# A change to a kernel

A Trainium2 kernel in Tile. Each change is traced through the code before it is run; then its result is given, and at the end why.

## The inputs

From the reference program:

~~~python
kernel_name = 'mk_pixart_seq_d2_seqx_r4_0e4c78'
~~~

The reference program's inputs, by name, type and shape:

~~~text
x: float32 [4, 512, 256]
cond_1024: float32 [4, 256]
ctx_1024: float32 [4, 64, 256]
mask_BxS2_bf0: bool [4, 64]
L0_xcond_ada_w: float32 [256, 1536]
L0_xcond_ada_b: float32 [1536]
L0_xcond_qkv_w: float32 [256, 768]
L0_xcond_qkv_b: float32 [768]
L0_xcond_sa_proj_w: float32 [256, 256]
L0_xcond_sa_proj_b: float32 [256]
L0_xcond_q_w: float32 [256, 256]
L0_xcond_q_b: float32 [256]
L0_xcond_kv_w: float32 [256, 512]
L0_xcond_kv_b: float32 [512]
L0_xcond_ca_proj_w: float32 [256, 256]
L0_xcond_ca_proj_b: float32 [256]
L0_xcond_fc1_w: float32 [256, 1024]
L0_xcond_fc1_b: float32 [1024]
L0_xcond_fc2_w: float32 [1024, 256]
L0_xcond_fc2_b: float32 [256]
L1_xcond_W_mod: float32 [256, 1536]
L1_xcond_b_mod: float32 [1536]
L1_xcond_W_qkv: float32 [256, 768]
L1_xcond_b_qkv: float32 [768]
L1_xcond_W_proj: float32 [256, 256]
L1_xcond_b_proj: float32 [256]
L1_xcond_W_qc: float32 [256, 256]
L1_xcond_b_qc: float32 [256]
L1_xcond_W_kvc: float32 [256, 512]
L1_xcond_b_kvc: float32 [512]
L1_xcond_W_cproj: float32 [256, 256]
L1_xcond_b_cproj: float32 [256]
L1_xcond_W_mlp1: float32 [256, 1024]
L1_xcond_b_mlp1: float32 [1024]
L1_xcond_W_mlp2: float32 [1024, 256]
L1_xcond_b_mlp2: float32 [256]
~~~

## The kernel

This version passes the check below.

~~~python
from contextlib import ExitStack, nullcontext
import concourse.bass as bass
import concourse.tile as tile
from concourse import mybir
from concourse.masks import make_identity
from concourse._compat import with_exitstack
F32 = mybir.dt.float32
F32R = mybir.dt.float32r
I32 = mybir.dt.int32
AF = mybir.ActivationFunctionType
ALU = mybir.AluOpType
AX = mybir.AxisListType
PSUM = bass.MemoryType.PSUM
B, N, D, S, DF = 4, 512, 256, 64, 1024
NT = N // 128
EPS = 1e-6
SCALE = 0.25
BIG = 1e30
def rowb(ap, n=128):
    return ap.unsqueeze(0).broadcast_to([n, ap.shape[-1]])
def raw(ap):
    return ap.bitcast(F32)
class Stream:
    def __init__(self, gen, ahead=None):
        self.gen, self.used, self.done, self.ahead = gen, 0.0, False, ahead
    def step(self):
        try:
            with self.ahead() if self.ahead else nullcontext():
                self.used += next(self.gen) or 1.0
        except StopIteration:
            self.done = True
def side_by_side(*streams):
    live = [[s, s.used, q, r] for s, q, r in streams if not s.done]
    while live:
        e = min(live, key=lambda e: (e[0].used - e[1]) / (e[2] * e[3]))
        s, start, quota, _ = e
        if s.used - start >= quota - 1e-6:
            live.remove(e)
            continue
        s.step()
        if s.done:
            live.remove(e)
def run(gen):
    for _ in gen:
        pass
@with_exitstack
def tile_pixart2(ctx: ExitStack, tc: tile.TileContext, a: dict, out: bass.AP):
    nc = tc.nc
    pe, dve, act, pool, sp = nc.tensor, nc.vector, nc.scalar, nc.gpsimd, nc.sync
    const = ctx.enter_context(tc.tile_pool(name="const", bufs=1))
    wts = ctx.enter_context(tc.tile_pool(name="wts", bufs=1))
    work = ctx.enter_context(tc.tile_pool(name="work", bufs=2))
    psum = ctx.enter_context(tc.tile_pool(name="psum", bufs=2, space=PSUM))
    dram = ctx.enter_context(tc.tile_pool(name="dram", bufs=2, space=bass.MemoryType.DRAM))
    def bank(name, tag):
        return psum.tile([128, 512], F32, name=name, tag=tag, bufs=2 if tag in ("S", "ST") else 1)
    pv = bank("pv", "pv")
    ident = const.tile([128, 128], F32, name="ident")
    make_identity(nc, ident)
    blk = const.tile([128, 8], F32, name="blk")
    dve.tensor_reduce(blk, ident.rearrange("p (h r) -> p h r", h=8), AX.X, ALU.add)
    mhalf = const.tile([128, 4], F32, name="mhalf")
    pool.memset(mhalf, -0.5)
    x = [const.tile([128, NT, D], F32, name=f"x{b}") for b in range(B)]
    condT = const.tile([128, 2, B], F32, name="condT")
    siluT = const.tile([128, 2, B], F32, name="siluT")
    one1 = const.tile([1, 128], F32R, name="one1")
    keep = const.tile([128, B], F32, name="keep")
    mrow = const.tile([1, B * S], F32R, name="mrow")
    Qs = [const.tile([128, 2, 512], F32R, name=f"Qs{i}") for i in range(NQ)]
    Ks = [const.tile([128, 2, 512], F32R, name=f"Ks{i}") for i in range(NQ)]
    Kd = [dram.tile([128, 2, 2, B * S], F32, name=f"Kd{l}", bufs=1) for l in range(2)]
    Vd = [dram.tile([B, 128, 8, 34], F32, name=f"Vd{l}", bufs=1) for l in range(2)]
    L0 = dict(pre="L0_xcond_", mod="ada_w", modb="ada_b", qkv="qkv_w", qkvb="qkv_b", sp="sa_proj_w", spb="sa_proj_b",
              q="q_w", qb="q_b", kv="kv_w", kvb="kv_b", cp="ca_proj_w", cpb="ca_proj_b",
              f1="fc1_w", f1b="fc1_b", f2="fc2_w", f2b="fc2_b", lnctx=False, mask=True, gelu=AF.Gelu)
    L1 = dict(pre="L1_xcond_", mod="W_mod", modb="b_mod", qkv="W_qkv", qkvb="b_qkv", sp="W_proj", spb="b_proj",
              q="W_qc", qb="b_qc", kv="W_kvc", kvb="b_kvc", cp="W_cproj", cpb="b_cproj",
              f1="W_mlp1", f1b="b_mlp1", f2="W_mlp2", f2b="b_mlp2", lnctx=True, mask=False, gelu=AF.Gelu_apprx_tanh)
    LAY = (L0, L1)
    def inp(l, k):
        return a[LAY[l]["pre"] + LAY[l][k]]
    latest = []
    def split_into(wh, wl, src, ncol, nm, tag):
        nk = wh.shape[1]
        if ncol <= 256:
            pieces = [(slice(c, c + 2), slice(0, ncol)) for c in range(0, nk, 2)]
        else:
            pieces = [(slice(c, c + 1), slice(f, min(ncol, f + 512))) for f in range(0, ncol, 512) for c in range(nk)]
        for i, (cs, fs) in enumerate(pieces):
            shape = [cs.stop - cs.start, fs.stop - fs.start]
            stg = work.tile([128] + shape, F32, name=f"stg{nm}{i}", tag=tag, bufs=TB[tag])
            sp.dma_start(out=stg, in_=src[:, cs, fs])
            dve.tensor_copy(wh[:, cs, fs], stg)
            pool.tensor_tensor(wl[:, cs, fs], stg, raw(wh[:, cs, fs]), ALU.subtract)
            yield
    def load_split(l, key, nk, ncol, tag):
        wh = wts.tile([128, nk, ncol], F32R, name=f"{key}H{l}", tag=f"{key}H")
        wl = wts.tile([128, nk, ncol], F32R, name=f"{key}L{l}", tag=f"{key}L")
        W[l][key] = wh, wl
        yield from split_into(wh, wl, inp(l, key).rearrange("(c p) f -> p c f", p=128), ncol, f"{key}{l}", tag)
    def load_cols(l, key, n):
        t = wts.tile([128, n], F32, name=f"{key}c{l}", tag=f"{key}c")
        sp.dma_start(out=t, in_=inp(l, key).rearrange("(j p) -> p j", p=128))
        return t
    def load_row(l, key, lo, hi):
        t = wts.tile([128, hi - lo], F32, name=f"{key}r{l}", tag=f"{key}r")
        sp.dma_start(out=t, in_=rowb(inp(l, key)[lo:hi]))
        return t
    W = [dict(m={}), dict(m={})]
    def load_qkv(l, tag):
        W[l]["qkvbc"] = load_cols(l, "qkvb", 6)
        W[l]["bv"] = load_row(l, "qkvb", 512, 768)
        yield from load_split(l, "qkv", 2, 768, tag)
    def load_sp(l, tag):
        W[l]["spbr"] = load_row(l, "spb", 0, D)
        yield from load_split(l, "sp", 2, D, tag)
    def load_q(l, tag):
        W[l]["qbc"] = load_cols(l, "qb", 2)
        yield from load_split(l, "q", 2, D, tag)
    def load_cp(l, tag):
        W[l]["cpbr"] = load_row(l, "cpb", 0, D)
        yield from load_split(l, "cp", 2, D, tag)
    def load_f1(l, tag):
        W[l]["f1bc"] = load_cols(l, "f1b", 8)
        yield from load_split(l, "f1", 2, DF, tag)
    def load_f2(l, tag):
        W[l]["f2br"] = load_row(l, "f2b", 0, D)
        yield from load_split(l, "f2", 8, D, tag)
    def prods(out, lhs, rhs, start=True, stop=True):
        n = len(lhs)
        for i, ((lh, ll), (rh, rl)) in enumerate(zip(lhs, rhs)):
            pe.matmul(out=out, lhsT=lh, rhs=rh, start=start and i == 0, stop=False)
            pe.matmul(out=out, lhsT=lh, rhs=rl, start=False, stop=False)
            pe.matmul(out=out, lhsT=ll, rhs=rh, start=False, stop=stop and i == n - 1)
    def tchunks(T, lo, hi):
        return [(T[:, 0, c, lo:hi], T[:, 1, c, lo:hi]) for c in range(2)]
    def wchunks(w, lo, hi):
        return [(w[0][:, c, lo:hi], w[1][:, c, lo:hi]) for c in range(w[0].shape[1])]
    def mod_cols(l, names):
        w = inp(l, "mod").rearrange("(c p) f -> p c f", p=128)
        m = W[l]["m"]
        if "mb" not in m:
            m["mb"] = load_cols(l, "modb", 12)
        mb = m["mb"]
        for name in names:
            i = dict(sh_a=0, s1_a=1, sh_m=3, s1_m=4)[name]
            wt = work.tile([128, 2, 256], F32, name=f"mw{l}{i}", tag="g1", bufs=TB["g1"])
            sp.dma_start(out=wt, in_=w[:, :, i * 256:(i + 1) * 256])
            t = wts.tile([128, 2, B], F32, name=f"{name}{l}", tag=f"{name}{l}")
            ps = bank(f"modp{l}{i}", "h1")
            for j in range(2):
                for c in range(2):
                    pe.matmul(out=ps[:, j * 4:j * 4 + 4], lhsT=wt[:, c, j * 128:(j + 1) * 128], rhs=siluT[:, c, :],
                              start=c == 0, stop=c == 1)
            for j in range(2):
                if name[1] == "1":
                    dve.tensor_scalar(t[:, j, :], ps[:, j * 4:j * 4 + 4], mb[:, 2 * i + j:2 * i + j + 1], 1.0, ALU.add, ALU.add)
                else:
                    dve.tensor_scalar(t[:, j, :], ps[:, j * 4:j * 4 + 4], mb[:, 2 * i + j:2 * i + j + 1], None, ALU.add)
            m[name] = t
            yield
    def mod_rows(l):
        w = inp(l, "mod").rearrange("(c p) f -> p c f", p=128)
        for name, i in (("g_a", 2), ("g_m", 5)):
            wt = work.tile([128, 2, 256], F32, name=f"mw{l}{i}", tag="g1", bufs=TB["g1"])
            sp.dma_start(out=wt, in_=w[:, :, i * 256:(i + 1) * 256])
            ps = bank(f"modp{l}{i}", "h1")
            for c in range(2):
                pe.matmul(out=ps[0:B, 0:256], lhsT=siluT[:, c, :], rhs=wt[:, c, :], start=c == 0, stop=c == 1)
            bt = work.tile([B, 2, 256], F32, name=f"mgb{l}{i}", tag="g1", bufs=TB["g1"])
            sp.dma_start(out=bt[:, 0, :], in_=rowb(inp(l, "modb")[i * 256:(i + 1) * 256], B))
            dve.tensor_tensor(bt[:, 1, :], ps[0:B, 0:256], bt[:, 0, :], ALU.add)
            gd = dram.tile([B, 256], F32, name=f"{name}d{l}", tag=f"{name}d{l}", bufs=1)
            sp.dma_start(out=gd, in_=bt[:, 1, :])
            W[l]["m"][name] = gd
            yield
    def ln_rows(out, xt, n, nm, tg):
        st = work.tile([128, n, 6], F32, name=f"st{nm}", tag="st" + tg)
        mv = work.tile([128, n, 2], F32, name=f"mv{nm}", tag="mv" + tg)
        for t in range(n):
            dve.bn_stats(st[:, t, :], xt[:, t, :])
            dve.bn_aggr(mv[:, t, :], st[:, t, :])
        ve = work.tile([128, n], F32, name=f"ve{nm}", tag="ve" + tg)
        pool.tensor_scalar(ve, mv[:, :, 1], EPS, None, ALU.add)
        rs = work.tile([128, n], F32, name=f"rs{nm}", tag="rs" + tg)
        pool.tensor_tensor(rs, ve, mhalf[:, 0:n], ALU.pow)
        for t in range(n):
            dve.tensor_scalar(out[:, t, :], xt[:, t, :], mv[:, t, 0:1], rs[:, t:t + 1], ALU.subtract, ALU.mult)
    def turn2(ps, rows):
        for c in range(2):
            for t in range(2):
                pe.transpose(ps[:, c * 256 + t * 128:c * 256 + (t + 1) * 128], rows[:, t, c * 128:(c + 1) * 128], ident)
        return ps.rearrange("p (c n) -> p c n", c=2)
    def parts(H, L, y, lo=pool):
        dve.tensor_copy(H, y)
        lo.tensor_tensor(L, y, raw(H), ALU.subtract)
    def modulated(T, at, pt, b, sh, s1, nm, tag, lo=pool):
        y = work.tile([128, 2, 256], F32, name=f"y{nm}", tag=tag, bufs=TB[tag])
        for c in range(2):
            act.activation(y[:, c, :], pt[:, c, :], AF.Identity, bias=sh[:, c, b:b + 1], scale=s1[:, c, b:b + 1])
        parts(T[:, 0, :, at:at + 256], T[:, 1, :, at:at + 256], y, lo)
    class Job:
        pass
    def pre(job, tags=("mq",), lo=pool):
        nb = [0]
        def pbank(name):
            nb[0] += 1
            return bank(name, tags[nb[0] % len(tags)])
        l, b, nm = job.l, job.b, f"a{job.n}"
        m = W[l]["m"]
        w, bc = W[l]["qkv"], W[l]["qkvbc"]
        T = work.tile([128, 2, 2, 512], F32R, name=f"T{nm}", tag="T", bufs=1)
        for hf in range(2):
            xn = work.tile([128, 2, D], F32, name=f"xn{nm}{hf}", tag="xp", bufs=TB["xp"])
            ln_rows(xn, x[b][:, 2 * hf:2 * hf + 2, :], 2, f"{nm}{hf}", "p")
            yield 1
            pt = turn2(pbank(f"lnp{nm}{hf}"), xn)
            modulated(T, hf * 256, pt, b, m["sh_a"], m["s1_a"], f"{nm}{hf}", "xp", lo)
            yield 1
        job.qd = dram.tile([256, 3, 512], F32R, name=f"qd{job.n}", tag="qd", bufs=2)
        job.kd = dram.tile([256, 3, 512], F32R, name=f"kd{job.n}", tag="kd", bufs=2)
        Tc = tchunks(T, 0, 512)
        for j in range(2):
            for k, dst in ((0, job.qd), (2, job.kd)):
                un = f"{'qk'[k // 2]}{nm}{j}"
                ps = pbank(f"pr{un}")
                prods(ps, wchunks(w, (k + j) * 128, (k + j + 1) * 128), Tc)
                y = work.tile([128, 512], F32, name=f"y{un}", tag="xp", bufs=TB["xp"])
                act.activation(y, ps, AF.Identity, bias=bc[:, k + j:k + j + 1])
                cmp = work.tile([128, 2, 512], F32R, name=f"cmp{un}", tag="cmp", bufs=NC)
                parts(cmp[:, 0, :], cmp[:, 1, :], y, lo)
                put_rows(dst, cmp, j, k == 0)
                yield 6
        for t2 in range(2):
            ps = pbank(f"vp{nm}{t2}")
            for i in range(2):
                t = 2 * t2 + i
                prods(ps[:, i * 256:(i + 1) * 256], tchunks(T, t * 128, (t + 1) * 128), wchunks(w, 512, 768))
            for i in range(2):
                v = work.tile([128, 16, 17], F32, name=f"V{nm}{2 * t2 + i}", tag="V", bufs=8)
                pool.memset(v[:, :, 16:17], 1.0)
                r = lambda ap: ap.rearrange("p (h d) -> p h d", d=16)
                dve.tensor_tensor(v[:, :, 0:16], r(ps[:, i * 256:(i + 1) * 256]), r(W[l]["bv"]), ALU.add)
                job.V.append(v)
            yield 6
    def put_rows(dst, cmp, j, is_q):
        d = dst[128 * j:128 * j + 128]
        if is_q:
            sp.dma_start(out=raw(d[:, 0:2, :]), in_=raw(cmp))
            sp.dma_start(out=raw(d[:, 2, :]), in_=raw(cmp[:, 0, :]))
        else:
            sp.dma_start(out=raw(d[:, 0:2, :]), in_=raw(cmp[:, 0, :]).unsqueeze(1).broadcast_to([128, 2, 512]))
            sp.dma_start(out=raw(d[:, 2, :]), in_=raw(cmp[:, 1, :]))
    def stack(job, qd):
        n = (4 * job.n + qd) % NQ
        for dst, src in ((Qs[n], job.qd), (Ks[n], job.kd)):
            v = src.rearrange("(q i p r) g n -> q p (r g) i n", q=4, i=2, p=2)
            for par in range(2):
                ins = sp.dma_start(out=raw(dst[64 * par:64 * par + 48, :, :]), in_=raw(v[qd, par])).ins
        latest[:] = [ins]
        job.QK[qd] = (Qs[n], Ks[n])
    def self_pass1(job, qd):
        nm = f"s{job.n}_{qd}"
        Q, K = job.QK[qd]
        mx = work.tile([128, 16], F32, name=f"mx{nm}", tag="mx")
        for i in range(2):
            for qt in range(4):
                for par in range(2):
                    r = 64 * par
                    s = bank(f"S{nm}{i}{par}{qt}", "S")
                    pe.matmul(out=s, lhsT=Q[r:r + 62, i, qt * 128:(qt + 1) * 128], rhs=K[r:r + 62, i, :], start=True, stop=True)
                    k = par * 8 + i * 4 + qt
                    dve.tensor_reduce(mx[:, k:k + 1], s, AX.X, ALU.max, negate=True)
                    yield 1
        mhl = work.tile([128, 2, 2, 8], F32R, name=f"mhl{nm}", tag="mhl")
        mp = mx.rearrange("p (r k) -> p r k", r=2)
        dve.tensor_copy(mhl[:, :, 0, :], mp)
        dve.tensor_tensor(mhl[:, :, 1, :], mp, raw(mhl[:, :, 0, :]), ALU.subtract)
        pm = bank(f"pm{nm}", "S")
        pe.transpose(pm[0:32, 0:128], raw(mhl).rearrange("p r u k -> p (r u k)"), ident)
        mr = work.tile([32, 128], F32R, name=f"mr{nm}", tag="mr", bufs=1)
        act.copy(mr, pm[0:32, 0:128])
        for par in range(2):
            r = 64 * par + 62
            ins = sp.dma_start(out=raw(Q[r:r + 2, :, :]), in_=raw(mr[16 * par:16 * par + 16, :])).ins
        latest[:] = [ins]
        yield 1
    def self_pass2(job, qd):
        nm = f"t{job.n}_{qd}"
        Q, K = job.QK[qd]
        for kt in range(4):
            P = []
            for g in range(4):
                i, par = g // 2, g % 2
                r = 64 * par
                st = bank(f"ST{nm}{kt}{g}", "ST")
                pe.matmul(out=st, lhsT=K[r:r + 64, i, kt * 128:(kt + 1) * 128], rhs=Q[r:r + 64, i, :], start=True, stop=True)
                p = work.tile([128, 512], F32, name=f"P{nm}{kt}{g}", tag="P", bufs=NP)
                e = act.activation(p, st, AF.Exp, scale=SCALE).ins
                P.append(p)
                yield 1
            for g in range(4):
                mm = pe.matmul(out=pv[32 * g:32 * g + 17, :], lhsT=job.V[kt][:, 4 * qd + g, :], rhs=P[g], start=kt == 0, stop=kt == 3).ins
                if g == 0:
                    tc.add_manual_dep(mm, e.name, mybir.DependencyInfo(mybir.DependencyClass.Sync, mybir.DependencyReason.DATA),
                                      reason="side by side")
            yield 4
        oraw = work.tile([128, 512], F32, name=f"or{nm}", tag="oraw", bufs=1)
        act.copy(oraw, pv)
        pt = bank(f"op{nm}", "ST")
        for qt in range(4):
            pe.transpose(pt[:, qt * 128:(qt + 1) * 128], oraw[:, qt * 128:(qt + 1) * 128], ident)
        rl = work.tile([128, 4, 4, 1], F32, name=f"rl{nm}", tag="rl")
        lv = pt.rearrange("p (t g c) -> p t g c", t=4, g=4)
        dve.reciprocal(rl, lv[:, :, :, 16:17])
        ov = job.otok.rearrange("p t (q g d) -> p t q g d", q=4, g=4)
        dve.tensor_tensor(ov[:, :, qd], lv[:, :, :, 0:16], rl.broadcast_to([128, 4, 4, 16]), ALU.mult)
        yield 1
    def gate_row(l, name, b, nm):
        g = work.tile([128, D], F32, name=f"{name}{nm}", tag=name, bufs=1)
        sp.dma_start(out=g, in_=W[l]["m"][name][b:b + 1, :].broadcast_to([128, D]))
        return g
    def cross_keys(job):
        l, b, nm = job.l, job.b, f"x{job.n}"
        kc = work.tile([128, 2, 2, 1, S], F32, name=f"kc{nm}", tag="kc", bufs=1)
        sp.dma_start(out=kc[:, :, :, 0, :], in_=Kd[l][:, :, :, b * S:(b + 1) * S])
        job.Vc = work.tile([128, 8, 34], F32, name=f"Vc{nm}", tag="Vc", bufs=1)
        sp.dma_start(out=job.Vc, in_=Vd[l][b])
        job.Kb = work.tile([128, 2, 2, 512], F32R, name=f"Kb{nm}", tag="Kb", bufs=1)
        for j in range(2):
            for h in range(2):
                pool.tensor_tensor(job.Kb[:, j, h].rearrange("p (g k) -> p g k", g=8), kc[:, j, h].broadcast_to([128, 8, S]),
                                   blk.unsqueeze(2).broadcast_to([128, 8, S]), ALU.mult)
    def post(job, hf, tags):
        l, b, nm = job.l, job.b, f"p{job.n}_{hf}_"
        w, m = W[l], W[l]["m"]
        sx = x[b][:, 2 * hf:2 * hf + 2, :]
        g, nb = f"g{hf}", [0]
        def hbank(name):
            nb[0] += 1
            return bank(name, tags[nb[0] % len(tags)])
        def new_T(un):
            return work.tile([128, 2, 2, 256], F32R, name=f"T{un}{nm}", tag=f"T{hf}", bufs=1)
        def tmp(un, shape=(2, 256)):
            return work.tile([128] + list(shape), F32, name=f"{un}{nm}", tag=g, bufs=TB[g])
        def next_weights(load):
            if l == 0 and b == B - 1:
                job.used[load] = job.used.get(load, 0) + 1
                if job.used[load] == 2:
                    run(load(1, g))
        def rows_T(rows, un):
            T = new_T(un)
            pt = turn2(hbank(f"tp{un}{nm}"), rows)
            act.copy(T[:, 0], pt)
            dve.tensor_tensor(T[:, 1], pt, raw(T[:, 0]), ALU.subtract)
            return T
        def project(T, wk, un):
            ps = hbank(f"{un}{nm}")
            for i in range(2):
                prods(ps[:, i * 256:(i + 1) * 256], tchunks(T, i * 128, (i + 1) * 128), wchunks(wk, 0, D))
            return ps.rearrange("p (t d) -> p t d", t=2)
        def add_gated(ps, bias, gate, un):
            t = tmp(f"gt{un}")
            dve.tensor_tensor(t, ps, bias.unsqueeze(1).broadcast_to([128, 2, D]), ALU.add)
            pool.tensor_tensor(t, t, gate.unsqueeze(1).broadcast_to([128, 2, D]), ALU.mult)
            pool.tensor_tensor(sx, sx, t, ALU.add)
        if hf == 0:
            job.g_a = gate_row(l, "g_a", b, nm)
            cross_keys(job)
        T = rows_T(job.otok[:, 2 * hf:2 * hf + 2, :], "o")
        yield 1
        add_gated(project(T, w["sp"], "sp"), w["spbr"], job.g_a, "a")
        yield 3
        next_weights(load_sp)
        xn = tmp("xc")
        ln_rows(xn, sx, 2, f"c{nm}", g)
        yield 1
        T = rows_T(xn, "c")
        pool.tensor_tensor(sx, sx, w["cpbr"].unsqueeze(1).broadcast_to([128, 2, D]), ALU.add)
        yield 1
        ps = hbank(f"qc{nm}").rearrange("p (j n) -> p j n", j=2)
        y = tmp("yq")
        for j in range(2):
            prods(ps[:, j, :], wchunks(w["q"], j * 128, (j + 1) * 128), tchunks(T, 0, 256))
        for j in range(2):
            act.activation(y[:, j, :], ps[:, j, :], AF.Identity, bias=w["qbc"][:, j:j + 1])
        Q = work.tile([128, 2, 2, 256], F32R, name=f"Q{nm}", tag=f"T{hf}", bufs=1)
        parts(Q[:, 0], Q[:, 1], y)
        yield 3
        next_weights(load_q)
        oc = work.tile([128, 2, D], F32, name=f"oc{nm}", tag=f"oc{hf}", bufs=1)
        units = [(qt, j) for qt in range(2) for j in range(2)]
        E, Pt = {}, {}
        def scores(u):
            qt, j = u
            un = f"{nm}{qt}{j}"
            s = hbank(f"cS{un}")
            qh, ql = (Q[:, h, j, qt * 128:(qt + 1) * 128] for h in range(2))
            masked = LAY[l]["mask"]
            sv = s.rearrange("p (h k) -> p h k", h=8)
            pe.matmul(out=s, lhsT=qh, rhs=job.Kb[:, j, 0], start=True, stop=False)
            pe.matmul(out=s, lhsT=qh, rhs=job.Kb[:, j, 1], start=False, stop=False)
            pe.matmul(out=s, lhsT=ql, rhs=job.Kb[:, j, 0], start=False, stop=not masked)
            if masked:
                pe.matmul(out=sv, lhsT=one1, rhs=mrow[:, b * S:(b + 1) * S].unsqueeze(1).broadcast_to([1, 8, S]),
                          start=False, stop=True)
            mx = work.tile([128, 8], F32, name=f"mxx{un}", tag="mx" + g)
            dve.tensor_reduce(mx, sv, AX.X, ALU.max)
            e = tmp(f"E{un}", (8, S))
            dve.tensor_tensor(e, sv, mx.unsqueeze(2).broadcast_to([128, 8, S]), ALU.subtract)
            act.activation(e, e, AF.Exp, scale=SCALE)
            E[u] = e
        def turn(u):
            un = f"{nm}{u[0]}{u[1]}"
            ef = E.pop(u).rearrange("p h k -> p (h k)")
            pt = hbank(f"cT{un}")
            for i in range(4):
                pe.transpose(pt[:, i * 128:(i + 1) * 128], ef[:, i * 128:(i + 1) * 128], ident)
            p = tmp(f"cP{un}", (512,))
            if LAY[l]["mask"]:
                act.mul(p, pt, keep[:, b:b + 1])
            else:
                act.copy(p, pt)
            Pt[u] = p
        def values(qt):
            o = hbank(f"cO{nm}{qt}")
            for j in range(2):
                p = Pt.pop((qt, j))
                for i in range(4):
                    k = 4 * j + i
                    pe.matmul(out=o[:, 34 * k:34 * k + 34], lhsT=p[:, i * 128:(i + 1) * 128], rhs=job.Vc[:, k, :], start=True, stop=True)
            ov = o[:, 0:272].rearrange("p (h d) -> p h d", d=17)
            rl = work.tile([128, 16, 1], F32, name=f"rlx{nm}{qt}", tag="rl" + g)
            dve.reciprocal(rl, ov[:, :, 16:17])
            dve.tensor_tensor(oc[:, qt, :].rearrange("p (h d) -> p h d", d=16), ov[:, :, 0:16], rl.broadcast_to([128, 16, 16]), ALU.mult)
        for i in range(len(units) + 1):
            if i < len(units):
                scores(units[i])
                yield 2
            if i >= 1:
                turn(units[i - 1])
                yield 1
                if i % 2 == 0:
                    values(units[i - 1][0])
                    yield 2
        T = rows_T(oc, "x")
        yield 1
        dve.tensor_tensor(sx, project(T, w["cp"], "cp"), sx, ALU.add)
        yield 3
        next_weights(load_cp)
        if hf == 0:
            job.g_m = gate_row(l, "g_m", b, nm)
        xn = tmp("xm")
        ln_rows(xn, sx, 2, f"m{nm}", g)
        yield 1
        T = new_T("m")
        modulated(T, 0, turn2(hbank(f"tpm{nm}"), xn), b, m["sh_m"], m["s1_m"], f"m{nm}", g)
        yield 1
        G = work.tile([128, 8, 256], F32, name=f"G{nm}", tag="T" if hf else "G", bufs=1)
        for f2 in range(4):
            ps = hbank(f"f1{nm}{f2}")
            for i in range(2):
                f = 2 * f2 + i
                prods(ps[:, i * 256:(i + 1) * 256], wchunks(w["f1"], f * 128, (f + 1) * 128), tchunks(T, 0, 256))
            for i in range(2):
                f = 2 * f2 + i
                act.activation(G[:, f, :], ps[:, i * 256:(i + 1) * 256], AF.Identity, bias=w["f1bc"][:, f:f + 1])
            yield 3
        next_weights(load_f1)
        act.activation(G, G, LAY[l]["gelu"])
        ps = hbank(f"f2{nm}")
        for f2 in range(4):
            fs = slice(2 * f2, 2 * f2 + 2)
            H = work.tile([128, 2, 256], F32R, name=f"H{nm}{f2}", tag=f"H{hf}", bufs=HB)
            L = work.tile([128, 2, 256], F32R, name=f"L{nm}{f2}", tag=f"L{hf}", bufs=HB)
            parts(H, L, G[:, fs, :], dve if f2 in FD else pool)
            for i in range(2):
                prods(ps[:, i * 256:(i + 1) * 256],
                      [(H[:, u, i * 128:(i + 1) * 128], L[:, u, i * 128:(i + 1) * 128]) for u in range(2)],
                      [(w["f2"][0][:, 2 * f2 + u, :], w["f2"][1][:, 2 * f2 + u, :]) for u in range(2)],
                      start=f2 == 0 and i == 0, stop=f2 == 3 and i == 1)
            yield 3
        add_gated(ps.rearrange("p (t d) -> p t d", t=2), w["f2br"], job.g_m, "m")
        if l == 1:
            sp.dma_start(out=out[b].rearrange("(t p) d -> p t d", p=128)[:, 2 * hf:2 * hf + 2, :], in_=sx)
        next_weights(load_f2)
        yield 1
    def cross_prep(l):
        nm = f"k{l}"
        kt = work.tile([128, 2, 2, 512], F32R, name=f"kvT{l}", tag="G", bufs=1)
        kvw = (kt[:, 0], kt[:, 1])
        yield from split_into(kt[:, 0], kt[:, 1], inp(l, "kv").rearrange("(c p) f -> p c f", p=128), 512, f"kv{l}", "g0")
        kvbc = load_cols(l, "kvb", 4)
        bvc = work.tile([128, D], F32, name=f"bvc{l}", tag="oc0", bufs=1)
        sp.dma_start(out=bvc, in_=rowb(inp(l, "kvb")[256:512]))
        yield
        ct = work.tile([128, 2, D], F32, name=f"ctx{l}", tag="g0", bufs=TB["g0"])
        cv = a["ctx_1024"].rearrange("(i b) s d -> i b s d", b=2)
        for i in range(2):
            for bb in range(2):
                sp.dma_start(out=ct[64 * bb:64 * bb + 64, i, :], in_=cv[i, bb])
        if LAY[l]["lnctx"]:
            ln_rows(ct, ct, 2, nm, "g0")
        T = work.tile([128, 2, 2, 512], F32R, name=f"T{nm}", tag="Kb", bufs=1)
        Td = T.rearrange("p h c (b u s) -> p h c b u s", b=B, u=2)
        pt = turn2(bank(f"ctp{nm}", "h0"), ct)
        for c in range(2):
            pd = pt[:, c, :].rearrange("p (b s) -> p b s", b=B)
            for u in range(2):
                act.copy(Td[:, 0, c, :, u, :], pd)
                dve.tensor_tensor(Td[:, 1, c, :, u, :], pd, raw(Td[:, 0, c, :, u, :]), ALU.subtract)
        yield
        tk = [(Td[:, 0, c, :, 0, :], Td[:, 1, c, :, 0, :]) for c in range(2)]
        for j in range(2):
            ps = bank(f"kcp{nm}{j}", "h0")[:, 0:256]
            prods(ps, wchunks(kvw, j * 128, (j + 1) * 128), tk)
            y = work.tile([128, 2, 256], F32, name=f"kcy{nm}{j}", tag="g0", bufs=TB["g0"])
            act.activation(y[:, 0, :], ps, AF.Identity, bias=kvbc[:, j:j + 1])
            kc = work.tile([128, 2, 256], F32R, name=f"kcs{nm}{j}", tag="kc", bufs=1)
            parts(kc[:, 0, :], kc[:, 1, :], y[:, 0, :])
            sp.dma_start(out=Kd[l][:, j], in_=raw(kc))
            yield
        for b in range(B):
            ps = bank(f"vcp{nm}{b}", "h0")
            prods(ps[:, 0:256], [(T[:, 0, c, b * 128:(b + 1) * 128], T[:, 1, c, b * 128:(b + 1) * 128]) for c in range(2)],
                  wchunks(kvw, 256, 512))
            vt = work.tile([128, 8, 34], F32, name=f"vt{nm}{b}", tag="Vc", bufs=1)
            pool.memset(vt, 0.0)
            r = lambda ap: ap.rearrange("p (i u d) -> p i u d", u=2, d=16)
            for u in range(2):
                us = slice(64 * u, 64 * u + 64)
                pool.memset(vt[us, :, 17 * u + 16:17 * u + 17], 1.0)
                dve.tensor_tensor(vt[us, :, 17 * u:17 * u + 16], r(ps[us, 0:256])[:, :, u, :], r(bvc[us])[:, :, u, :], ALU.add)
            sp.dma_start(out=Vd[l][b], in_=vt)
            yield
    sp.dma_start(out=x[0], in_=a["x"][0].rearrange("(t p) d -> p t d", p=128))
    for c in range(2):
        sp.dma_start(out=condT[:, c, :], in_=a["cond_1024"][:, c * 128:(c + 1) * 128].rearrange("b p -> p b"))
    act.activation(siluT, condT, AF.Silu)
    run(mod_cols(0, ("sh_a", "s1_a")))
    run(load_qkv(0, "g0"))
    sp.dma_start(out=x[1], in_=a["x"][1].rearrange("(t p) d -> p t d", p=128))
    ones = work.tile([2, 8, 128], F32R, name="ones", tag="otok", bufs=1)
    pool.memset(raw(ones), 1.0)
    pool.memset(raw(one1), 1.0)
    o2 = raw(ones).rearrange("p a b -> p (a b)").rearrange("p (i n) -> p i n", i=2)
    for t, e in zip(Qs + Ks, [dve, dve, pool] * 2):
        e.memset(raw(t), 0.0)
    dve.memset(pv, 0.0)
    for t in Ks:
        for par in range(2):
            sp.dma_start(out=raw(t[64 * par + 62:64 * par + 64, :, :]), in_=o2)
    mu = work.tile([1, B * S], I32, name="mu", tag="oc1", bufs=1)
    msk = a["mask_BxS2_bf0"]
    sp.dma_start(out=mu, in_=msk.rearrange("b s -> (b s)").unsqueeze(0))
    pool.tensor_scalar(mrow, mu, -BIG, None, ALU.mult)
    mc = const.tile([128, B], I32, name="mc")
    for u in range(2):
        sp.dma_start(out=mc[64 * u:64 * u + 64, :], in_=msk.rearrange("b s -> s b"))
    pool.tensor_scalar(keep, mc, -1.0, 1.0, ALU.mult, ALU.add)
    jobs = []
    for n in range(2 * B):
        j = Job()
        j.n, j.l, j.b = n, n // B, n % B
        j.V, j.QK, j.used = [], {}, {}
        jobs.append(j)
    NJ = len(jobs)
    NS = 4 * NJ
    def prepare():
        for b in range(2, B):
            sp.dma_start(out=x[b], in_=a["x"][b].rearrange("(t p) d -> p t d", p=128))
            yield
        yield from mod_rows(0)
        yield from load_sp(0, "g1")
        yield from cross_prep(0)
        yield from load_q(0, "g1")
        yield from load_cp(0, "g1")
        yield from mod_cols(0, ("sh_m", "s1_m"))
        yield from load_f1(0, "g1")
        yield from load_f2(0, "g1")
        yield from mod_cols(1, ("sh_a", "s1_a", "sh_m", "s1_m"))
        yield from mod_rows(1)
        yield from cross_prep(1)
    def lead(p, n):
        o = p[n] if isinstance(p, (list, tuple)) else p
        return (lambda: tc.high_priority(offset=o)) if o else None
    def quad(s):
        return jobs[s // 4], s % 4
    run(pre(jobs[0], ["mq", "S", "ST"], dve))
    stack(jobs[0], 0)
    stack(jobs[0], 1)
    run(self_pass1(jobs[0], 0))
    for n in range(NJ + 1):
        beside = []
        if n == 0:
            beside.append((Stream(prepare(), lambda: tc.issue_after(latest[0])), 24.0))
        if n + 1 < NJ:
            if n + 1 == B:
                run(load_qkv(1, "xp"))
            beside.append((Stream(pre(jobs[n + 1]), lead(PP, n)), QP))
        if n >= 1:
            end = n == NJ
            beside.append((Stream(post(jobs[n - 1], 0, TAIL[0] if end else ["h0"]), lead(PH, n)), QH))
            beside.append((Stream(post(jobs[n - 1], 1, TAIL[1] if end else ["h1"]), lead(PH, n)), QH))
        if n == NJ:
            side_by_side(*[(st, 1e9, 1.0) for st, _ in beside])
            break
        job = jobs[n]
        job.otok = work.tile([128, NT, D], F32, name=f"ot{n}", tag="otok", bufs=1)
        for u in range(4):
            s = 4 * n + u
            steps = [(Stream(self_pass2(job, u), lead(P2, n)), 33.0, 1.0)]
            if s + 2 < NS:
                stack(*quad(s + 2))
            if s + 1 < NS:
                steps.append((Stream(self_pass1(*quad(s + 1)), lead(P1, n)), 17.0, 1.0))
            side_by_side(*steps, *[(st, q / 4 if u < 3 else 1e9, q / 4e9 if u == 3 else 1.0) for st, q in beside])
TB = dict(g0=3, g1=3, xp=3)
TAIL = (["h0", "mq", "S"], ["h1", "ST"])
NQ, NP, HB, NC = 3, 4, 2, 1
FD = (1, 3)
P1, P2, PP, PH = 0, 0, 0, 0
QP, QH = 80.0, 50.0
_INS = None
_OUTS = [((4, 512, 256), "float32")]
def kernel(**inputs):
    import numpy as _np
    import concourse.bacc as _bacc
    import concourse.tile as _tile
    from concourse import mybir as _mybir
    from concourse.bass_utils import run_bass_kernel_spmd as _run
    nc = _bacc.Bacc("TRN2", target_bir_lowering=False, num_devices=1)
    arrays, args = {}, {}
    for name, v in inputs.items():
        v = _np.ascontiguousarray(v)
        if v.dtype.kind == "b":
            wide = _np.zeros(v.shape + (4,), _np.uint8)
            wide[..., 0] = v.view(_np.uint8)
            v = wide.view(_np.int32)[..., 0]
        arrays[f"in_{name}_dram"] = v
        args[name] = nc.dram_tensor(f"in_{name}_dram", v.shape, _mybir.dt.from_np(v.dtype), kind="ExternalInput").ap()
    outs = []
    for i, (shape, dtype) in enumerate(_OUTS):
        dt = _mybir.dt.from_np(_np.dtype(dtype))
        outs.append(nc.dram_tensor(f"out_{i}_dram", shape, dt, kind="ExternalOutput").ap())
    with _tile.TileContext(nc, schedule_with_timeline_sim=True) as tc:
        tile_pixart2(tc, args, outs[0])
    r = _run(nc, [arrays], core_ids=[0])
    return r.results[0]["out_0_dram"]
~~~

## The check

Each version is built for the chip and then run in the instruction-level simulator with its race detector on. The run must end, and the outputs must be finite and agree with the reference within bounds. A version can fail by a data race, a semaphore race, a deadlock, NaN or inf, wrong values, a read of memory that it has not written, or a refusal by the build. The simulator fills memory that was never written with NaN and refuses most reads of bytes that still belong to an earlier tile. Tile gives a tile its slot at its first write; tiles of one tag take their slots in the order in which the code first writes them, while other ready work may be reordered; a deadlock over slots is found when the kernel is built. The race detector takes semaphore waits and drains, with what follows from them, as order. Queue order serves between TensorE's matmuls and transposes, except in the row-tile case below; on another engine it does not order a compute instruction's write after an earlier compute instruction's read, whatever the distance. It also counts as data races, when nothing orders them, two engines on one PSUM bank and 32-partition quadrant, reads included; two matmuls from different row tiles of one tiling mode into one bank and quadrant; and two Pool instructions in which different Q7 cores both read or both write the same 16 partitions, the cores being counted from each operand's start partition. A wait on an engine's compute instruction covers its earlier compute instructions. Most reads of SBUF or PSUM bytes last written under another tensor's name are refused, padding included.

## Change 1, to the kernel above

~~~diff
--- before.py
+++ after.py
@@ -67,7 +67,7 @@
     one1 = const.tile([1, 128], F32R, name="one1")
     keep = const.tile([128, B], F32, name="keep")
     mrow = const.tile([1, B * S], F32R, name="mrow")
-    Qs = [const.tile([128, 2, 512], F32R, name=f"Qs{i}") for i in range(NQ)]
+    Qs = [const.tile([128, 2, 2, 512], F32R, name=f"Qs{i}") for i in range(NQ)]
     Ks = [const.tile([128, 2, 512], F32R, name=f"Ks{i}") for i in range(NQ)]
     Kd = [dram.tile([128, 2, 2, B * S], F32, name=f"Kd{l}", bufs=1) for l in range(2)]
     Vd = [dram.tile([B, 128, 8, 34], F32, name=f"Vd{l}", bufs=1) for l in range(2)]
@@ -257,7 +257,8 @@
         for dst, src in ((Qs[n], job.qd), (Ks[n], job.kd)):
             v = src.rearrange("(q i p r) g n -> q p (r g) i n", q=4, i=2, p=2)
             for par in range(2):
-                ins = sp.dma_start(out=raw(dst[64 * par:64 * par + 48, :, :]), in_=raw(v[qd, par])).ins
+                rows = slice(64 * par, 64 * par + 48)
+                ins = sp.dma_start(out=raw(dst[rows, par] if dst is Qs[n] else dst[rows]), in_=raw(v[qd, par])).ins
         latest[:] = [ins]
         job.QK[qd] = (Qs[n], Ks[n])
     def self_pass1(job, qd):
@@ -269,7 +270,7 @@
                 for par in range(2):
                     r = 64 * par
                     s = bank(f"S{nm}{i}{par}{qt}", "S")
-                    pe.matmul(out=s, lhsT=Q[r:r + 62, i, qt * 128:(qt + 1) * 128], rhs=K[r:r + 62, i, :], start=True, stop=True)
+                    pe.matmul(out=s, lhsT=Q[0:124, par, i, qt * 128:(qt + 1) * 128], rhs=K[0:124, i, :], start=True, stop=True)
                     k = par * 8 + i * 4 + qt
                     dve.tensor_reduce(mx[:, k:k + 1], s, AX.X, ALU.max, negate=True)
                     yield 1
@@ -282,8 +283,7 @@
         mr = work.tile([32, 128], F32R, name=f"mr{nm}", tag="mr", bufs=1)
         act.copy(mr, pm[0:32, 0:128])
         for par in range(2):
-            r = 64 * par + 62
-            ins = sp.dma_start(out=raw(Q[r:r + 2, :, :]), in_=raw(mr[16 * par:16 * par + 16, :])).ins
+            ins = sp.dma_start(out=raw(Q[124 + 2 * par:126 + 2 * par, par]), in_=raw(mr[16 * par:16 * par + 16, :])).ins
         latest[:] = [ins]
         yield 1
     def self_pass2(job, qd):
@@ -295,7 +295,7 @@
                 i, par = g // 2, g % 2
                 r = 64 * par
                 st = bank(f"ST{nm}{kt}{g}", "ST")
-                pe.matmul(out=st, lhsT=K[r:r + 64, i, kt * 128:(kt + 1) * 128], rhs=Q[r:r + 64, i, :], start=True, stop=True)
+                pe.matmul(out=st, lhsT=K[:, i, kt * 128:(kt + 1) * 128], rhs=Q[:, par, i, :], start=True, stop=True)
                 p = work.tile([128, 512], F32, name=f"P{nm}{kt}{g}", tag="P", bufs=NP)
                 e = act.activation(p, st, AF.Exp, scale=SCALE).ins
                 P.append(p)
@@ -550,7 +550,7 @@
     dve.memset(pv, 0.0)
     for t in Ks:
         for par in range(2):
-            sp.dma_start(out=raw(t[64 * par + 62:64 * par + 64, :, :]), in_=o2)
+            sp.dma_start(out=raw(t[124 + 2 * par:126 + 2 * par, :, :]), in_=o2)
     mu = work.tile([1, B * S], I32, name="mu", tag="oc1", bufs=1)
     msk = a["mask_BxS2_bf0"]
     sp.dma_start(out=mu, in_=msk.rearrange("b s -> (b s)").unsqueeze(0))
@@ -600,9 +600,8 @@
                 run(load_qkv(1, "xp"))
             beside.append((Stream(pre(jobs[n + 1]), lead(PP, n)), QP))
         if n >= 1:
-            end = n == NJ
-            beside.append((Stream(post(jobs[n - 1], 0, TAIL[0] if end else ["h0"]), lead(PH, n)), QH))
-            beside.append((Stream(post(jobs[n - 1], 1, TAIL[1] if end else ["h1"]), lead(PH, n)), QH))
+            beside.append((Stream(post(jobs[n - 1], 0, TAGS[n][0]), lead(PH, n)), QH))
+            beside.append((Stream(post(jobs[n - 1], 1, TAGS[n][1]), lead(PH, n)), QH))
         if n == NJ:
             side_by_side(*[(st, 1e9, 1.0) for st, _ in beside])
             break
@@ -616,10 +615,12 @@
             if s + 1 < NS:
                 steps.append((Stream(self_pass1(*quad(s + 1)), lead(P1, n)), 17.0, 1.0))
             side_by_side(*steps, *[(st, q / 4 if u < 3 else 1e9, q / 4e9 if u == 3 else 1.0) for st, q in beside])
-TB = dict(g0=3, g1=3, xp=3)
-TAIL = (["h0", "mq", "S"], ["h1", "ST"])
-NQ, NP, HB, NC = 3, 4, 2, 1
-FD = (1, 3)
+TB = dict(g0=3, g1=3, xp=2)
+TAGS = {n: (["h0"], ["h1"]) for n in range(1, 7)}
+TAGS[7] = (["h0"], ["h1"])
+TAGS[8] = (["h0", "mq", "S"], ["h1", "ST"])
+NQ, NP, HB, NC = 3, 3, 1, 1
+FD = (0, 2, 3)
 P1, P2, PP, PH = 0, 0, 0, 0
 QP, QH = 80.0, 50.0
 _INS = None
~~~

### Trace

1. The diff, hunk by hunk.
 - `Qs` becomes `[128, 2, 2, 512]`: a parity axis, 8 KiB per partition instead of 4, three tiles.
 - `stack`: Q rows go to `dst[rows, par]`, K rows to `dst[rows]`.
 - `self_pass1`: the matmul takes partitions 0:124 of `Q[.., par, i]` and of `K`. The `mr` rows go to partitions 124..127 of Q.
 - `self_pass2`: the matmul takes all 128 partitions.
 - Setup: ones go into K rows 124..127.
 - `post` streams: tags come from `TAGS[n]`.
 - Constants: `xp` 3 to 2, `NP` 4 to 3, `HB` 2 to 1, `FD` (1,3) to (0,2,3).

2. Space. Q grows 3 × 4096 = 12288 bytes per partition. `xp` loses one 2048-byte slot and `P` loses one 2048-byte slot. `H0`, `L0`, `H1`, `L1` lose 2048 each, which is 8192. The total freed is 12288, so the net is 0 and the space is that of the fitting version.

3. Stack shapes. `v` is `q p (r g) i n`, so `v[qd, par]` is [48, 2, 512]. `dst[rows, par]` on the 4-D tile gives [48, 2, 512], and `dst[rows]` on K gives the same. `dst is Qs[n]` is true on the first pair and false on the second. For par=1 the rows are 64..111. Shapes agree, and dim 0 alone carries the partitions.

4. Do the wider matmuls read unwritten bytes? `e.memset(raw(t), 0.0)` runs over the whole of every tile in `Qs + Ks`, the new axis included. Q for par=0 holds data in 0..47 and zero in 48..123; K holds data in 0..47 and 64..111 and zeros between. The par=0 product adds 0 × finite K over 64..111. Every byte is written under its own name, so nothing is unwritten.

5. The maximum rows. `mhl` flattens to (r u k), 32 rows with k = i*4+qt. `mr[16*par:16*par+16]` has 16 × 128 = 2048 elements, and `Q[124+2*par:126+2*par, par]` has 2 × 2 × 512 = 2048, ordered (u, i, qt, n). For par=0 the rows are 124 and 125; for par=1 they are 126 and 127. In `self_pass2`, par=0 multiplies K's ones in 124..127 by Q rows 124, 125 (the hi and lo negated maximum) and by 126, 127, which stay zero in plane 0. The sum is score minus maximum, as intended.

6. Do stale maxima reach pass 1 when a slot is reused (s=0 and s=3 share slot 0)? The pass 1 operands stop at partition 124, and the stale rows begin there. Closed by `Q[0:124, par, ...]`. Other-parity rows of a plane are never written after the memset.

7. Row tiles. Earlier the operands started at 0 and 64; now all start at 0 with 124 or 128 rows, so only one row tile is used. The `S` and `ST` banks have two slots each, as before.

8. `TAGS`: n=1..7 gives `["h0"], ["h1"]` and n=8 gives the tail lists. These equal the former `TAIL` choice, since NJ = 8. The loop reads `TAGS[n]` only for n>=1.

9. `xp` = 2. In `pre`, `xn` of a half is consumed by `turn2` before the next; `y` takes the other slot and `parts` frees it. The order xn, y, xn, y never needs a third live tile. `load_qkv(1, "xp")` stages a piece, copies and subtracts it, then moves on. No cycle appears.

10. `HB` = 1. In each `f2` trip H and L are written by `parts`, read by six products per half, and then next written on the following trip. H(1) waits for the products of trip 0, which need nothing from trip 1. `FD` only moves the subtraction between VectorE and GpSimd; the operands are all in SBUF, legal for both.

11. `NP` = 3. The loop for one `kt`:
 - `p = work.tile(..., tag="P", bufs=NP)`, then `e = act.activation(p, st, AF.Exp, ...)` for g = 0, 1, 2, 3.
 - Only afterwards, the value matmuls with `rhs=P[g]`.
 - At g == 0: `tc.add_manual_dep(mm, e.name, ... Sync ...)`.
 After the first loop `e` names the exp of g=3. By hand, for job 0, quad 0, kt=0: exp 0, 1, 2 take slots 0, 1, 2. Exp 3 is the first write of the fourth P tile and needs a freed slot.

12. Who frees one? P[0] is read only by value matmul g=0, P[1] by g=1, P[2] by g=2. Value matmul g=0 waits by the manual dependency on exp 3. Exp 3 waits for a slot, and slot 0 is freed only by value matmul g=0. Through slot 0 that is a cycle: exp 3 → release of P[0] → matmul g=0 → exp 3.

13. Can slot 1 or 2 be freed first? Matmul g=1 carries no manual edge and needs only P[1] and V. It would have to be placed ahead of matmul g=0. Both write the tile `pv`, one bank, at partitions 0..16 and 32..48. Accesses of one bank within a tensor are tracked by bank, and two TensorE instructions there keep queue order, so g=1 stays behind g=0. The code leans on this too: only g == 0 gets the "side by side" edge, which holds all four together only if the later ones follow it. So g=1 and g=2 also stand behind exp 3, and all three slots are held. The one doubt is whether this order also binds disjoint quadrants of the bank; the Trainium skill does not say.

14. With `NP` = 4 exp 3 had a fourth slot, and the next kt's exp 0 waited only on matmul g=0, already satisfiable. So four was the least count. `side_by_side` and `high_priority` add no writer or reader of P that could free a slot.

15. Weighing. The Q layout, maximum rows, memsets, tags, space and the other buffer counts hold. The first `self_pass2` needs four live P tiles with three slots, while the matmul that would free the first waits on the fourth exp. The forecast is a slot deadlock found when the kernel is built, before any value is computed. It fails to occur only if g=1 may be scheduled before g=0.

Verdict before the run: it deadlocks (chance of passing: 15 in 100).

### Result

The version deadlocked.

~~~text
DeadlockException: Deadlock detected!
Tile vtk01_948 (needed by I-949, InstMemset from kernel.py::529) is waiting for a slot of tag 'Vc' of pool 'work' (bufs=1); all of that tag's slots are held by vtk00_896.
Tile Va20_2094 (needed by I-2095, InstMemset from kernel.py::242) is waiting for a slot of tag 'V' of pool 'work' (bufs=8); all of that tag's slots are held by Va00_288, Va01_291, Va02_307, Va03_310, Va10_744, Va11_747, Va12_838, Va13_841.
Tile qkvbc1_4413 (needed by I-4414, InstDMACopy from kernel.py::104) is waiting for a slot of tag 'qkvbc' of pool 'wts' (bufs=1); all of that tag's slots are held by qkvbc0_124.
Tile qkvbr1_4415 (needed by I-4416, InstDMACopy from kernel.py::108) is waiting for a slot of tag 'qkvbr' of pool 'wts' (bufs=1); all of that tag's slots are held by qkvbr0_126.
Tile spbr1_6065 (needed by I-6066, InstDMACopy from kernel.py::108) is waiting for a slot of tag 'spbr' of pool 'wts' (bufs=1); all of that tag's slots are held by spbr0_580.
Tile g_ap1_0__3003 (needed by I-3004, InstDMACopy from kernel.py::322) is waiting for a slot of tag 'g_a' of pool 'work' (bufs=1); all of that tag's slots are held by g_ap0_0__1566.
Tile Pt0_003_430 (needed by I-431, InstActivation from kernel.py::300) is waiting for a slot of tag 'P' of pool 'work' (bufs=3); all of that tag's slots are held by Pt0_000_386, Pt0_001_409, Pt0_002_426.
Tile STt0_011_489 (needed by I-490, InstMatmult from kernel.py::298) is waiting for a slot of tag 'ST' of pool 'psum' (bufs=2); all of that tag's slots are held by STt0_003_428, STt0_010_485.
Tile g_mp1_0__3837 (needed by I-3838, InstDMACopy from kernel.py::322) is waiting for a slot of tag 'g_m' of pool 'work' (bufs=1); all of that tag's slots are held by g_mp0_0__2400.
Tile vpa21_2187 (needed by I-2188, InstMatmult from kernel.py::133) is waiting for a slot of tag 'mq' of pool 'psum' (bufs=1); all of that tag's slots are held by vpa20_2081.
[cut]
~~~

## Trying a fix

Steps 11 to 13 found it: Pt0_003_430 waits for a `P` slot while Pt0_000_386, Pt0_001_409 and Pt0_002_426 hold all three. The manual edge must end at an exponential that three slots admit, g=2; restoring `NP` would take back 2048 bytes.

~~~diff
--- before.py
+++ after.py
@@ -298,5 +298,7 @@
                 pe.matmul(out=st, lhsT=K[:, i, kt * 128:(kt + 1) * 128], rhs=Q[:, par, i, :], start=True, stop=True)
                 p = work.tile([128, 512], F32, name=f"P{nm}{kt}{g}", tag="P", bufs=NP)
-                e = act.activation(p, st, AF.Exp, scale=SCALE).ins
+                ex = act.activation(p, st, AF.Exp, scale=SCALE).ins
+                if g < NP:
+                    e = ex
                 P.append(p)
                 yield 1
~~~

Value matmul g=0 now waits on exp 2, which has a slot; its completion frees one for exp 3, and matmul g=3 still waits for exp 3 through `P[3]`. Later `kt` rounds take slots freed by earlier value matmuls, so no cycle remains. Tile sizes and the space total are unchanged. The remaining risk is a fault hidden behind the first, above all with `HB` = 1 or `xp` = 2, though both counts trace clean. Chance of passing: 84 in 100.

The patched version passed the check.

The patched version passed, which bears out that the edge's end was the fault. It was not run on a chip. The patch cures the fault for the check and keeps `NP` = 3. "must end at an exponential that three slots admit, g=2" is too narrow, since g=0 and g=1 are admitted too. It gives up the edge that held all four value matmuls behind exp 3. `NP` = 4 would keep it, given 2048 more bytes.

## Why change 1 failed

Rule, from the code and the check's slot rule: where the instruction on which the first release waits is itself the first write of a tile of the tag, the tiles of that tag written up to it must fit in its slots. Here the manual edge ended at the fourth exp, so that count was four. Before the change `NP` = 4 gave the fourth exp its own slot. With the edge at the third exp, the count is three.

On a chip. The build stops while the instructions are being ordered, so no program exists and nothing reaches a chip.

The trace in hindsight. The forecast was right, by the real cause. Steps 11 and 12 decided it. Recounted, the space sum in step 2 holds: 3 × 4096 = 12288 gained, 2048 + 2048 + 4 × 2048 = 12288 freed. Step 13 left open whether the value matmul of g=1 could go ahead of g=0 in the other quadrant of `pv`; the message shows all three slots still held, so it did not here. Which rule holds it back is not printed. The count of four in step 14 belongs to an edge that ends at exp 3, since the patched version passed with three. The layout, `xp` = 2 and `HB` = 1 also stand in the patched version, which passed the check.

To carry over. When a change lowers the buffer count of a tag, count the tiles of that tag written before the first consumer can run, and include any manual dependency that makes that consumer wait for a later write of the tag.
